# A change to a kernel

A Trainium2 kernel in Tile. Each change is traced through the code before it is run; then its result is given, and at the end why.

## The inputs

From the reference program:

~~~python
kernel_name = 'mk_conv_seq_d1_conv_nhwc256_79adce'
def setup_inputs(seed: int = 0):
    np.random.seed(seed)
    _w = jnp.asarray
    def _rec_inputs():
        import jax
        import jax.numpy as jnp
        _gk = jax.random.key(seed)
        x = -0.0002928 + 1 * jax.random.normal(jax.random.fold_in(_gk, 1), (4, 64, 64, 256), jnp.float32)
        return x
    x = _rec_inputs()
    def _L0_conv_setup():
        import jax, jax.numpy as jnp
        import numpy as np
        key = jax.random.key(seed)
        ks = jax.random.split(key, 8)
        B, W, H, C = (4, 64, 64, 256)
        C2 = C // 2
        s = 0.05
        x = jax.random.normal(ks[0], (B, W, H, C), dtype=jnp.float32)
        Wq = jax.random.normal(ks[1], (C, C2), dtype=jnp.float32) * s
        bq = jax.random.normal(ks[2], (C2,), dtype=jnp.float32) * s
        Wk = jax.random.normal(ks[3], (C, C2), dtype=jnp.float32) * s
        bk = jax.random.normal(ks[4], (C2,), dtype=jnp.float32) * s
        Wv = jax.random.normal(ks[5], (C, C), dtype=jnp.float32) * s
        bv = jax.random.normal(ks[6], (C,), dtype=jnp.float32) * s
        gamma = jnp.array([0.5], dtype=jnp.float32)
        return {'x': x, 'Wq': Wq, 'bq': bq, 'Wk': Wk, 'bk': bk, 'Wv': Wv, 'bv': bv, 'gamma': gamma}
    _L0_conv_all = _L0_conv_setup()
    _L0_conv_in = {k: v for k, v in _L0_conv_all.items() if k in ('Wq', 'bq', 'Wk', 'bk', 'Wv', 'bv', 'gamma', )}
    del _L0_conv_all
    return {
        "x": x,
        "L0_conv_Wq": _L0_conv_in["Wq"],
        "L0_conv_bq": _L0_conv_in["bq"],
        "L0_conv_Wk": _L0_conv_in["Wk"],
        "L0_conv_bk": _L0_conv_in["bk"],
        "L0_conv_Wv": _L0_conv_in["Wv"],
        "L0_conv_bv": _L0_conv_in["bv"],
        "L0_conv_gamma": _L0_conv_in["gamma"],
    }
~~~

## The kernel

This version passes the check below.

~~~python
from contextlib import ExitStack
from itertools import cycle
import concourse.bass as bass
import concourse.tile as tile
from concourse import mybir
from concourse.masks import make_identity
from concourse._compat import with_exitstack
F32 = mybir.dt.float32
F32R = mybir.dt.float32r
I32 = mybir.dt.int32
AF = mybir.ActivationFunctionType
ALU = mybir.AluOpType
AX = mybir.AxisListType
PSUM = bass.MemoryType.PSUM
DRAM = bass.MemoryType.DRAM
@with_exitstack
def kernel_body(
    ctx: ExitStack,
    tc: tile.TileContext,
    x: bass.AP,
    wq: bass.AP,
    bq: bass.AP,
    wk: bass.AP,
    bk: bass.AP,
    wv: bass.AP,
    bv: bass.AP,
    gamma: bass.AP,
    out: bass.AP,
):
    nc = tc.nc
    B, W, H, C = x.shape
    P = 128
    N = W * H
    C2 = C // 2
    NM = N // P
    KC = C // P
    NI = NM // 2
    Z_LOW, Z_HIGH = 2.0**-60, 2.0**80
    assert (C, C2, N, KC) == (256, P, 4096, 2)
    def columns(t, nb):
        return t.rearrange("b w h c -> b (w h c)").rearrange(
            "b (a s g f) -> b g a s f", a=P, s=2, f=nb
        )
    XB = 256
    xv, ov = columns(x, XB), columns(out, XB)
    const = ctx.enter_context(tc.tile_pool(name="const", bufs=1))
    def load_x(pool, b, g):
        t = pool.tile([P, 2, XB], F32, tag="x", name=f"x_{b}_{g}")
        nc.sync.dma_start(t, xv[b, g])
        return t
    ident = const.tile([P, P], F32, name="ident")
    make_identity(nc, ident)
    ones = const.tile([P, P], F32, name="ones")
    nc.vector.memset(ones, 1.0)
    wqk_sb = const.tile([P, KC, 2 * C2], F32, name="wqk_sb")
    nc.scalar.dma_start(wqk_sb[:, :, :C2], wq.rearrange("(k p) d -> p k d", p=P))
    nc.scalar.dma_start(wqk_sb[:, :, C2:], wk.rearrange("(k p) d -> p k d", p=P))
    wv_sb = const.tile([P, KC, C], F32, name="wv_sb")
    nc.scalar.dma_start(wv_sb, wv.rearrange("(k p) e -> p k e", p=P))
    bqk_sb = const.tile([P, 2 * C2], F32, name="bqk_sb")
    nc.scalar.dma_start(bqk_sb[:, :C2], bq.partition_broadcast(P))
    nc.scalar.dma_start(bqk_sb[:, C2:], bk.partition_broadcast(P))
    bv_sb = const.tile([P, KC], F32, name="bv_sb")
    for eh in range(KC):
        nc.scalar.dma_start(bv_sb[:, eh : eh + 1], bv[eh * P : (eh + 1) * P].unsqueeze(1))
    gam = const.tile([P, 1], F32, name="gam")
    nc.scalar.dma_start(gam, gamma.partition_broadcast(P))
    class Projection:
        def __init__(self, b, xpool, psum, xt_out, qk_out, v_out):
            self.b, self.xpool, self.psum = b, xpool, psum
            self.xt_out, self.qk_out, self.v_out = xt_out, qk_out, v_out
            self.xs, self.xt = {}, {}
        def load(self, g):
            if g < NI and g not in self.xs:
                self.xs[g] = load_x(self.xpool, self.b, g)
        def transposed(self, i):
            for g in range(i, i + 3):
                self.load(g)
            pool, tag = self.psum()
            tp = pool.tile([P, KC, 2, P], F32, tag=tag, name=f"xt_{self.b}_{i}")
            for k in range(KC):
                for s in range(2):
                    nc.tensor.transpose(
                        tp[:, k, s, :],
                        self.xs[i][:, s, k * P : (k + 1) * P],
                        ident,
                    )
            self.xt[i] = self.xt_out(i)
            nc.scalar.copy(self.xt[i], tp)
        def qk(self, i):
            pool, tag = self.psum()
            qk = pool.tile([P, 2, 2 * C2], F32, tag=tag, name=f"qk_{self.b}_{i}")
            for s in range(2):
                for k in range(KC):
                    nc.tensor.matmul(
                        qk[:, s, :],
                        self.xt[i][:, k, s, :],
                        wqk_sb[:, k, :],
                        start=(k == 0),
                        stop=(k == KC - 1),
                    )
            for dst, o in self.qk_out(i):
                w = dst.shape[2]
                nc.vector.tensor_tensor(
                    dst,
                    qk[:, :, o : o + w],
                    bqk_sb[:, o : o + w].unsqueeze(1).to_broadcast([P, 2, w]),
                    ALU.add,
                )
        def v(self, i):
            pool, tag = self.psum()
            vp = pool.tile([P, KC, C], F32, tag=tag, name=f"v_{self.b}_{i}")
            for eh in range(KC):
                for k in range(KC):
                    nc.tensor.matmul(
                        vp[:, eh, :],
                        wv_sb[:, k, eh * P : (eh + 1) * P],
                        self.xt[i][:, k].rearrange("p s a -> p (s a)"),
                        start=(k == 0),
                        stop=(k == KC - 1),
                    )
            to, bias, scale = self.v_out(i)
            for eh in range(KC):
                nc.scalar.activation(
                    to[:, eh, :],
                    vp[:, eh, :],
                    AF.Identity,
                    bias=bias[:, eh : eh + 1],
                    scale=scale,
                )
    NB = 256
    NJ = NB // P
    NG = N // NB
    NU = NM // 4
    STEPS = NG * NU
    LOOK = 3
    LAG = 1
    E = 2.0**-12
    UPPER = 1.0 - 2.0**-13
    again = const.tile([P, 1], I32, name="again")
    zall = const.tile([P, B * NG, NJ], F32, name="zall")
    bv4_sb = const.tile([P, KC], F32, name="bv4_sb")
    nc.scalar.mul(bv4_sb, bv_sb, 1.0 / E)
    with ExitStack() as fast:
        fast.enter_context(tc.manual_schedule())
        pool = lambda name, bufs, **kw: fast.enter_context(
            tc.tile_pool(name=name, bufs=bufs, **kw)
        )
        xpool, xtpool, qkv = pool("xpool", 3), pool("xtpool", LAG + 2), pool("qkv", 1)
        ppool, work, kpool = pool("ppool", 2), pool("work", 2), pool("kpool", 3)
        dram = pool("dram", 2, space=DRAM)
        ps_s = pool("ps_s", 2, space=PSUM)
        ps_o = pool("ps_o", 1, space=PSUM)
        ps_t = pool("ps_t", 1, space=PSUM)
        vh = qkv.tile([P, NM, C + 2], F32R, tag="vh", name="vh")
        vl = qkv.tile([P, NM, C + 2], F32R, tag="vl", name="vl")
        vd = qkv.tile([P, NM, C], F32R, tag="vd", name="vd")
        for t in (vh, vl):
            nc.vector.tensor_copy(t[:, :, C:], ones[:, : 2 * NM].rearrange("p (m t) -> p m t", t=2))
        images, qd, kf, units, loads, now = [], {}, {}, {}, {}, {}
        tags = cycle("ab")
        active = []
        def start(pieces):
            active.append(pieces)
            next(pieces)
        def proceed():
            for pieces in list(active):
                if next(pieces, StopIteration) is StopIteration:
                    active.remove(pieces)
        def image(b):
            def xt_out(i):
                return xtpool.tile([P, KC, 2, P], F32, tag="xt", name=f"xts_{b}_{i}")
            def qk_out(i):
                now["qk"] = work.tile([P, 2, 2 * C2], F32, tag="qk", name=f"qks_{b}_{i}")
                return ((now["qk"], 0),)
            def v_out(i):
                now["v4"] = work.tile([P, KC, C], F32, tag="v4", name=f"v4_{b}_{i}")
                return now["v4"], bv4_sb, 1.0 / E
            images.append(Projection(b, xpool, lambda: (ps_s, next(tags)), xt_out, qk_out, v_out))
            for g in range(NG):
                qd[b, g] = dram.tile([P, NJ, P], F32, tag=f"qd{g}", name=f"qd_{b}_{g}")
            for t in range(NU):
                kf[b, t] = dram.tile([P, 2, 2, 3 * P], F32R, tag=f"kf{t}", name=f"kf_{b}_{t}")
        def halved(f, x):
            h = f[:, :, 0, :]
            nc.scalar.activation(h, x, AF.Identity, scale=UPPER / 64)
            for j, s, op in ((1, -64.0, ALU.add), (2, 64.0 * (1.0 + E), ALU.subtract)):
                nc.vector.scalar_tensor_tensor(
                    f[:, :, j, :], h.bitcast(F32), s, x, ALU.mult, op
                )
        def project_qk(b, i):
            images[b].qk(i)
            x = now["qk"]
            for s in range(2):
                nc.sync.dma_start(qd[b, i // 2 + NG // 2 * s][:, i % 2, :], x[:, s, :C2])
            f = kpool.tile([P, 2, 3, P], F32R, tag="f", name=f"f_{b}_{i}", bufs=2)
            halved(f, x[:, :, C2:])
            nc.gpsimd.dma_start(kf[b, i // 2][:, i % 2], f.rearrange("p s j d -> p s (j d)"))
        def project_v(b, i):
            images[b].v(i)
            v4 = now["v4"]
            m = slice(2 * i, 2 * i + 2)
            h = vh[:, m, :C]
            nc.scalar.activation(h, v4, AF.Identity, scale=UPPER * E)
            for t, f in ((vl, 1.0 / E), (vd, 1.0 / E + 1.0)):
                nc.vector.scalar_tensor_tensor(
                    t[:, m, :C], h.bitcast(F32), -f, v4, ALU.mult, ALU.add
                )
        def load_q(b, g):
            t = work.tile([P, NJ, P], F32, tag="qr", name=f"qr_{b}_{g}")
            nc.sync.dma_start(t, qd[b, g])
            loads[b, "qr", g] = t
        def halve_q(b, g):
            t = work.tile([P, NJ, 3, P], F32R, tag="q", name=f"q_{b}_{g}")
            halved(t, loads.pop((b, "qr", g)))
            loads[b, "q", g] = t
        def load_k(b, u):
            if u < STEPS:
                t = kpool.tile([P, 4, 3, P], F32R, tag="k", name=f"k_{b}_{u}")
                nc.gpsimd.dma_start(t.rearrange("p (i s) f d -> p i s (f d)", s=2), kf[b, u % NU])
                loads[b, "k", u] = t
        def energy(b, u, k):
            g, t = divmod(u, NU)
            if k == 0:
                x = ppool.tile([P, 4, NB], F32, tag="x", name=f"x_{b}_{u}", bufs=3)
                y = ppool.tile([P, 4, NB], F32, tag="y", name=f"y_{b}_{u}")
                units[b, u] = x, y
            x, y = units[b, u]
            q, kt = loads[b, "q", g], loads[b, "k", u]
            sa = ps_s.tile([P, 2, NJ, P], F32, tag="a", name=f"sa_{b}_{u}_{k}")
            sb = ps_s.tile([P, 2, NJ, P], F32, tag="b", name=f"sb_{b}_{u}_{k}")
            for i in range(2):
                for to, f, first, last in ((sa, 0, True, False), (sa, 1, False, True), (sb, 2, True, True)):
                    nc.tensor.matmul(
                        to[:, i], kt[:, 2 * k + i, f, :], q[:, :, f, :], start=first, stop=last
                    )
            for to, sp, scale in ((x, sa, (1.0 + E) / E), (y, sb, -1.0 / E)):
                nc.scalar.activation(
                    to[:, 2 * k : 2 * k + 2, :],
                    sp.rearrange("p i j d -> p i (j d)"),
                    AF.Exp,
                    scale=scale,
                )
        def join(b, u):
            x, y = units[b, u]
            nc.vector.tensor_tensor(x, x, y, ALU.mult)
            units[b, u] = x
        def upper(b, u):
            h = ppool.tile([P, 4, NB], F32R, tag="h", name=f"h_{b}_{u}", bufs=3)
            nc.scalar.activation(h, units[b, u], AF.Identity, scale=UPPER)
            units[b, u] = units[b, u], h
        def halves(b, u):
            x, h = units[b, u]
            l = ppool.tile([P, 4, NB], F32R, tag="l", name=f"l_{b}_{u}")
            nc.vector.tensor_tensor(l, x, h.bitcast(F32), ALU.subtract)
            d = ppool.tile([P, 4, NB], F32R, tag="d", name=f"d_{b}_{u}")
            nc.vector.scalar_tensor_tensor(
                d, h.bitcast(F32), 1.0 + E, x, ALU.mult, ALU.subtract
            )
            units[b, u] = h, l, d
        def attend(b, u, j):
            g, t = divmod(u, NU)
            if t == j == 0:
                now["acc"] = [
                    ps_o.tile([P, C + 2], F32, tag=f"a{j}", name=f"a{j}_{b}_{g}")
                    for j in range(NJ)
                ]
                now["bb"] = ps_o.tile([P, NJ, C], F32, tag="bb", name=f"bb_{b}_{g}")
            h, l, d = units[b, u]
            a, bb = now["acc"][j], now["bb"]
            n = slice(j * P, (j + 1) * P)
            for out_, left, right in ((a, h, vh), (a, l, vl), (bb[:, j, :], d, vd)):
                for i in range(4):
                    m = 2 * t + i // 2 + NI * (i % 2)
                    nc.tensor.matmul(
                        out_,
                        left[:, i, n],
                        right[:, m, :],
                        start=(t == i == 0 and (left is h or left is d and j == 0)),
                        stop=(t == NU - 1 and i == 3 and left is not h),
                        skip_group_check=True,
                    )
            if t == NU - 1 and j == NJ - 1:
                now["o"] = work.tile([P, NJ, C], F32, tag="o", name=f"o_{b}_{g}")
                nc.scalar.copy(now["o"], bb)
        def whole(b, g):
            o = now["o"]
            for j in range(NJ):
                a = now["acc"][j]
                nc.vector.tensor_copy(zall[:, b * NG + g, j : j + 1], a[:, C : C + 1])
            for j in range(NJ):
                a = now["acc"][j]
                nc.vector.scalar_tensor_tensor(
                    o[:, j, :], a[:, :C], 1.0 + E, o[:, j, :], ALU.mult, ALU.add
                )
        def finish(b, g, o, xr):
            yield
            r = work.tile([P, NJ], F32, tag="r", name=f"r_{b}_{g}")
            nc.vector.reciprocal(r, zall[:, b * NG + g, :])
            nc.vector.tensor_tensor(r, r, gam.to_broadcast([P, NJ]), ALU.mult)
            for j in range(NJ):
                nc.scalar.activation(
                    o[:, j, :], o[:, j, :], AF.Identity, scale=r[:, j : j + 1]
                )
            yield
            yield
            tp = ps_t.tile([P, 2, NB], F32, tag="t", name=f"ot_{b}_{g}")
            for s in range(2):
                for j in range(NJ):
                    nc.tensor.transpose(
                        tp[:, s, j * P : (j + 1) * P], o[:, j, s * P : (s + 1) * P], ident
                    )
            yield
            nc.vector.tensor_tensor(xr, xr, tp, ALU.add)
            nc.gpsimd.dma_start(ov[b, g], xr)
        image(0)
        for b in range(B):
            pr = images[b]
            pr.transposed(0)
            for i in range(NI):
                if i + 1 < NI:
                    pr.transposed(i + 1)
                if i == NI - 1:
                    for k in range(2):
                        energy(b, 0, k)
                project_qk(b, i)
                if i == NI - 4:
                    load_q(b, 0)
                    load_k(b, 0)
                if i == NI - 3:
                    halve_q(b, 0)
                    load_k(b, 1)
                if i >= LAG:
                    project_v(b, i - LAG)
                proceed()
            load_k(b, 2)
            join(b, 0)
            upper(b, 0)
            for k in range(2):
                energy(b, 1, k)
            load_k(b, 3)
            for i in range(NI - LAG, NI):
                project_v(b, i)
            halves(b, 0)
            join(b, 1)
            upper(b, 1)
            for k in range(2):
                energy(b, 2, k)
            load_k(b, 4)
            for u in range(STEPS):
                g, t = divmod(u, NU)
                ahead = u + LOOK
                if ahead // NU + 1 < NG and ahead % NU == 3:
                    load_q(b, ahead // NU + 1)
                if u == STEPS - NU and b + 1 < B:
                    image(b + 1)
                if u >= STEPS - 2 and b + 1 < B:
                    images[b + 1].load(u - STEPS + 2)
                if t == NU - 3:
                    loads[b, "x", g] = load_x(xpool, b, g)
                for k in range(2):
                    if ahead < STEPS:
                        energy(b, ahead, k)
                    if k == 0 and u + 2 < STEPS:
                        join(b, u + 2)
                        upper(b, u + 2)
                load_k(b, ahead + 2)
                proceed()
                if u + 1 < STEPS:
                    halves(b, u + 1)
                if ahead // NU + 1 < NG and ahead % NU == 5:
                    halve_q(b, ahead // NU + 1)
                for j in range(NJ):
                    attend(b, u, j)
                if t == NU - 1:
                    whole(b, g)
                    start(finish(b, g, now["o"], loads.pop((b, "x", g))))
                proceed()
        while active:
            proceed()
    zs = const.tile([P, 1], F32, name="zs")
    zf = zall.rearrange("p n j -> p (n j)")
    ok = const.tile([P, B * NG * NJ], F32, name="ok")
    nc.vector.tensor_scalar(ok, zf, Z_LOW, None, ALU.is_ge)
    nc.vector.scalar_tensor_tensor(ok, zf, Z_HIGH, ok, ALU.is_le, ALU.mult)
    nc.vector.tensor_reduce(zs, ok, AX.X, ALU.min)
    nc.vector.tensor_scalar(zs, zs, 0.5, None, ALU.is_lt)
    with tc.tile_pool(name="ps_z", bufs=1, space=PSUM) as ps_z:
        zp = ps_z.tile([P, 1], F32, name="zp")
        nc.tensor.matmul(zp, ones, zs, start=True, stop=True)
        nc.vector.tensor_copy(again, zp)
    NB = 512
    NG = N // NB
    NJ = NB // P
    NP = NM // 2
    xg, og = columns(x, NB), columns(out, NB)
    with tc.If(nc.values_load(again[0:1, 0:1]) > 0), ExitStack() as general:
        pool = lambda name, bufs, **kw: general.enter_context(
            tc.tile_pool(name=name, bufs=bufs, **kw)
        )
        xpool, xtpool, qkv = pool("gx", 2), pool("gxt", 2), pool("gqkv", 1)
        ppool, work = pool("gp", NP + 2), pool("gw", 1)
        ps_s = pool("gs", 2, space=PSUM)
        ps_t = pool("gt", 2, space=PSUM)
        ps_o = pool("go", 1, space=PSUM)
        for b in range(B):
            pvT = qkv.tile([P, NM, C], F32, tag="pvT", name=f"gpvT_{b}")
            pq = qkv.tile([P, NM, P], F32, tag="pq", name=f"gpq_{b}")
            pk = qkv.tile([P, NM, P], F32, tag="pk", name=f"gpk_{b}")
            pqf = pq.rearrange("p j d -> p (j d)")
            pr = Projection(
                b,
                xpool,
                lambda: (ps_t, "t"),
                lambda i: xtpool.tile([P, KC, 2, P], F32, tag="xt", name=f"gxt_{b}_{i}"),
                lambda i: ((pq[:, i::NI, :], 0), (pk[:, i::NI, :], C2)),
                lambda i: (pvT[:, 2 * i : 2 * i + 2, :], bv_sb, 1.0),
            )
            for i in range(NI):
                pr.transposed(i)
                pr.qk(i)
                pr.v(i)
            for g in range(NG):
                ps = []
                mx = work.tile([P, 2, NB], F32, tag="mx", name=f"gmx_{b}_{g}")
                for t in range(NP):
                    sp = ps_s.tile([P, 2, NB], F32, tag="s", name=f"gs_{b}_{g}_{t}")
                    for h in range(2):
                        nc.tensor.matmul(
                            sp[:, h, :],
                            pk[:, 2 * t + h, :],
                            pqf[:, g * NB : (g + 1) * NB],
                            start=True,
                            stop=True,
                        )
                    p = ppool.tile([P, 2, NB], F32, tag="p", name=f"gp_{b}_{g}_{t}")
                    nc.scalar.copy(p, sp)
                    ps.append(p)
                    nc.vector.tensor_tensor(mx, mx if t else p, p, ALU.max)
                m1 = work.tile([P, NB], F32, tag="m1", name=f"gm1_{b}_{g}")
                nc.vector.tensor_tensor(m1, mx[:, 0, :], mx[:, 1, :], ALU.max)
                tp = ps_t.tile([P, NJ, P], F32, tag="t", name=f"gmt_{b}_{g}")
                for j in range(NJ):
                    nc.tensor.transpose(tp[:, j, :], m1[:, j * P : (j + 1) * P], ident)
                cm = work.tile([P, NJ], F32, tag="cm", name=f"gcm_{b}_{g}")
                nc.vector.tensor_reduce(cm, tp, AX.X, ALU.max)
                diag = work.tile([P, NJ, P], F32, tag="diag", name=f"gdiag_{b}_{g}")
                nc.vector.tensor_tensor(
                    diag,
                    ident.unsqueeze(1).to_broadcast([P, NJ, P]),
                    cm.unsqueeze(2).to_broadcast([P, NJ, P]),
                    ALU.mult,
                )
                sb = ps_t.tile([P, NB], F32, tag="t", name=f"gsb_{b}_{g}")
                nc.tensor.matmul(
                    sb, ones, diag.rearrange("p j n -> p (j n)"), start=True, stop=True
                )
                shift = work.tile([P, NB], F32, tag="shift", name=f"gshift_{b}_{g}")
                nc.vector.tensor_copy(shift, sb)
                ssum = work.tile([P, 2, NB], F32, tag="ssum", name=f"gssum_{b}_{g}")
                acc = [
                    ps_o.tile([P, NB], F32, tag=f"o{s}", name=f"go{s}_{b}_{g}")
                    for s in range(2)
                ]
                for t, p in enumerate(ps):
                    nc.vector.tensor_tensor(
                        p, p, shift.unsqueeze(1).to_broadcast([P, 2, NB]), ALU.subtract
                    )
                    nc.scalar.activation(p, p, AF.Exp)
                    if t == 0:
                        nc.vector.tensor_copy(ssum, p)
                    else:
                        nc.vector.tensor_tensor(ssum, ssum, p, ALU.add)
                    for h in range(2):
                        for s in range(2):
                            nc.tensor.matmul(
                                acc[s],
                                pvT[:, 2 * t + h, s * P : (s + 1) * P],
                                p[:, h, :],
                                start=(t == h == 0),
                                stop=(2 * t + h == NM - 1),
                            )
                xr = xpool.tile([P, 2, NB], F32, tag="xr", name=f"gxr_{b}_{g}")
                nc.sync.dma_start(xr, xg[b, g])
                nc.vector.tensor_tensor(ssum[:, 0, :], ssum[:, 0, :], ssum[:, 1, :], ALU.add)
                zb = ps_t.tile([P, NB], F32, tag="t", name=f"gzb_{b}_{g}")
                nc.tensor.matmul(zb, ones, ssum[:, 0, :], start=True, stop=True)
                r = work.tile([P, NB], F32, tag="r", name=f"gr_{b}_{g}")
                nc.vector.reciprocal(r, zb)
                for s in range(2):
                    y = work.tile([P, NB], F32, tag="y", name=f"gy_{b}_{g}_{s}")
                    nc.vector.scalar_tensor_tensor(y, r, gam, acc[s], ALU.mult, ALU.mult)
                    nc.vector.tensor_tensor(xr[:, s, :], xr[:, s, :], y, ALU.add)
                nc.sync.dma_start(og[b, g], xr)
_INS = [
    "x", "L0_conv_Wq", "L0_conv_bq", "L0_conv_Wk", "L0_conv_bk",
    "L0_conv_Wv", "L0_conv_bv", "L0_conv_gamma",
]
_OUT = (4, 64, 64, 256)
def kernel(**inputs):
    import numpy as _np
    import concourse.bacc as _bacc
    from concourse.bass_utils import run_bass_kernel_spmd as _run
    nc = _bacc.Bacc("TRN2", target_bir_lowering=False, num_devices=1)
    arrays, args = {}, []
    for name in _INS:
        a = _np.ascontiguousarray(inputs[name])
        arrays[f"in_{name}_dram"] = a
        args.append(
            nc.dram_tensor(
                f"in_{name}_dram", a.shape, mybir.dt.from_np(a.dtype), kind="ExternalInput"
            ).ap()
        )
    args.append(nc.dram_tensor("out_0_dram", _OUT, F32, kind="ExternalOutput").ap())
    with tile.TileContext(nc) as tc:
        kernel_body(tc, *args)
    r = _run(nc, [arrays], core_ids=[0])
    return r.results[0]["out_0_dram"]
~~~

## The check

Each version is built for the chip and then run in the instruction-level simulator with its race detector on. The run must end, and the outputs must be finite and agree with the reference within bounds. A version can fail by a data race, a semaphore race, a deadlock, NaN or inf, wrong values, a read of memory that it has not written, or a refusal by the build. The simulator fills memory that was never written with NaN and refuses most reads of bytes that still belong to an earlier tile. Tile gives a tile its slot at its first write; tiles of one tag take their slots in the order in which the code first writes them, while other ready work may be reordered; a deadlock over slots is found when the kernel is built.

## Change 1, to the kernel above

~~~diff
--- before.py
+++ after.py
@@ -74,7 +74,7 @@
             if g < NI and g not in self.xs:
                 self.xs[g] = load_x(self.xpool, self.b, g)
         def transposed(self, i):
-            for g in range(i, i + 3):
+            for g in range(i, i + 2):
                 self.load(g)
             pool, tag = self.psum()
             tp = pool.tile([P, KC, 2, P], F32, tag=tag, name=f"xt_{self.b}_{i}")
@@ -134,7 +134,6 @@
     NU = NM // 4
     STEPS = NG * NU
     LOOK = 3
-    LAG = 1
     E = 2.0**-12
     UPPER = 1.0 - 2.0**-13
     again = const.tile([P, 1], I32, name="again")
@@ -146,7 +145,7 @@
         pool = lambda name, bufs, **kw: fast.enter_context(
             tc.tile_pool(name=name, bufs=bufs, **kw)
         )
-        xpool, xtpool, qkv = pool("xpool", 3), pool("xtpool", LAG + 2), pool("qkv", 1)
+        xpool, xtpool, qkv = pool("xpool", 3), pool("xtpool", 3), pool("qkv", 1)
         ppool, work, kpool = pool("ppool", 2), pool("work", 2), pool("kpool", 3)
         dram = pool("dram", 2, space=DRAM)
         ps_s = pool("ps_s", 2, space=PSUM)
@@ -158,7 +157,8 @@
         for t in (vh, vl):
             nc.vector.tensor_copy(t[:, :, C:], ones[:, : 2 * NM].rearrange("p (m t) -> p m t", t=2))
         images, qd, kf, units, loads, now = [], {}, {}, {}, {}, {}
-        tags = cycle("ab")
+        energies = cycle((ps_s, tag) for tag in "ab")
+        outputs = cycle([(ps_o, "a0"), (ps_o, "a1"), (ps_o, "bb"), (ps_t, "t")])
         active = []
         def start(pieces):
             active.append(pieces)
@@ -176,7 +176,7 @@
             def v_out(i):
                 now["v4"] = work.tile([P, KC, C], F32, tag="v4", name=f"v4_{b}_{i}")
                 return now["v4"], bv4_sb, 1.0 / E
-            images.append(Projection(b, xpool, lambda: (ps_s, next(tags)), xt_out, qk_out, v_out))
+            images.append(Projection(b, xpool, lambda: next(now["banks"]), xt_out, qk_out, v_out))
             for g in range(NG):
                 qd[b, g] = dram.tile([P, NJ, P], F32, tag=f"qd{g}", name=f"qd_{b}_{g}")
             for t in range(NU):
@@ -313,40 +313,39 @@
             yield
             nc.vector.tensor_tensor(xr, xr, tp, ALU.add)
             nc.gpsimd.dma_start(ov[b, g], xr)
+        def begin(b, i):
+            if i == 8:
+                load_q(b, 0)
+            if i == 9:
+                halve_q(b, 0)
+            if 8 <= i <= 10:
+                load_k(b, i - 8)
+            if i >= 10:
+                energy(b, (i - 10) // 2, i % 2)
+            if i in (12, 14):
+                join(b, i // 2 - 6)
+            if i in (13, 15):
+                upper(b, i // 2 - 6)
+                load_k(b, i // 2 - 3)
         image(0)
         for b in range(B):
             pr = images[b]
-            pr.transposed(0)
-            for i in range(NI):
+            if b == 0:
+                now["banks"] = energies
+                pr.transposed(0)
+                pr.transposed(1)
+                project_qk(b, 0)
+            for i in range(1, NI):
+                if i == 3:
+                    now["banks"] = outputs
                 if i + 1 < NI:
                     pr.transposed(i + 1)
-                if i == NI - 1:
-                    for k in range(2):
-                        energy(b, 0, k)
+                begin(b, i)
                 project_qk(b, i)
-                if i == NI - 4:
-                    load_q(b, 0)
-                    load_k(b, 0)
-                if i == NI - 3:
-                    halve_q(b, 0)
-                    load_k(b, 1)
-                if i >= LAG:
-                    project_v(b, i - LAG)
+                project_v(b, i - 1)
                 proceed()
-            load_k(b, 2)
-            join(b, 0)
-            upper(b, 0)
-            for k in range(2):
-                energy(b, 1, k)
-            load_k(b, 3)
-            for i in range(NI - LAG, NI):
-                project_v(b, i)
             halves(b, 0)
-            join(b, 1)
-            upper(b, 1)
-            for k in range(2):
-                energy(b, 2, k)
-            load_k(b, 4)
+            project_v(b, NI - 1)
             for u in range(STEPS):
                 g, t = divmod(u, NU)
                 ahead = u + LOOK
@@ -354,8 +353,15 @@
                     load_q(b, ahead // NU + 1)
                 if u == STEPS - NU and b + 1 < B:
                     image(b + 1)
-                if u >= STEPS - 2 and b + 1 < B:
-                    images[b + 1].load(u - STEPS + 2)
+                if u >= STEPS - 3 and b + 1 < B:
+                    now["banks"] = energies
+                    if u == STEPS - 3:
+                        images[b + 1].load(0)
+                    elif u == STEPS - 2:
+                        images[b + 1].transposed(0)
+                    else:
+                        images[b + 1].transposed(1)
+                        project_qk(b + 1, 0)
                 if t == NU - 3:
                     loads[b, "x", g] = load_x(xpool, b, g)
                 for k in range(2):
~~~

### Trace

1. Hunks in order.
- `transposed` prefetches x for `range(i, i + 2)`: tag "x" of `xpool` (3 slots) and of `gx` (2 slots).
- `LAG` is removed; `xtpool` stays at 3 slots.
- `tags` becomes two cycles: `energies` over `ps_s` "a", "b" (2 slots each), `outputs` over `ps_o` "a0", "a1", "bb" and `ps_t` "t" (1 slot each).
- `Projection` takes its PSUM tile from `next(now["banks"])`.
- New `begin(b, i)` moves `load_q`, `halve_q`, `load_k` 0..4, `energy` 0..2, `join`, `upper` into trips 8..15; the loop runs i = 1..15.
- The last steps of image b run `load(0)`, `transposed(0)`, `transposed(1)`, `project_qk(b + 1, 0)`.

Constants: NM=32, NI=16, NG=16, NU=8, STEPS=128.

2. The cycles. `itertools.cycle` stores the items of the generator, so `energies` repeats. `now["banks"]` is set at b=0 before the first `transposed`, and at u=125 before the next image's. From i=3 `energy` alone uses `ps_s` until u=125.

3. PSUM space. Projection tiles are 2·2·128, 2·256 and 2·256 fp32, 2 KiB each. "a0" and "a1" held 258 fp32 = 1032 B, padded to a bank; now the tag maximum is 2048 B, still one bank. Total 4 + 3 + 1 = 8 banks, unchanged. SBUF pools keep their tags and counts.

4. Are the borrowed banks free at i=3? `whole(b-1, 15)` reads a0 and a1 at u=127, and `nc.scalar.copy(now["o"], bb)` frees bb. `finish` is driven thus: `start` reaches yield 1; `proceed()` at the end of u=127 runs the reciprocal part; i=1 passes the bare yield; i=2 runs the transposes into `tp`; i=3's `proceed()` runs `tensor_tensor(xr, xr, tp, ALU.add)`. So "t" is still live during the body of i=3. That body takes three tiles: `transposed(4)` a0, `qk(3)` a1, `v(2)` bb. "t" comes fourth, at i=4, after the add. For later images the phase matters: i=3..14 take 36 tiles, i=15 takes 2, `project_v(b, 15)` 1, total 39, and 39 mod 4 = 3. The phase therefore shifts. For b=1, `outputs` starts at index 3, which is (ps_t, "t"): `transposed(4)` at i=3 of b=1 asks for "t" while `ot_0_15` holds its only slot.

5. Following that. `ot_0_15` is released after its reader, the VectorE add, which the code issues in `proceed()` at the end of i=3, after the request. Order in i=3 of b=1:
- `transposed(4)`: TensorE transposes into "t", needing the release; then ScalarE `nc.scalar.copy(self.xt[i], tp)`.
- `project_qk(1, 3)`: TensorE matmuls into a0, VectorE `tensor_tensor` bias add reading them, `halved` on ScalarE and VectorE.
- `project_v(1, 2)`: TensorE, ScalarE, VectorE `scalar_tensor_tensor` twice.
- `proceed()`: VectorE add reading `ot_0_15`.

Does the add depend by data on anything after the blocked transposes? No: it needs `xr` (loaded at u=125) and `tp` (written at i=2). So if ready work were reordered, the add could run first. The section sits under `tc.manual_schedule()`, whose rules are not printed. With queues in code order: the Trainium skill, "PSUM — Partial Sum Buffer", states that VectorE's queue is strict FIFO and that matmuls start and complete in program order. The add then stands behind the bias add of `qk(3)`, which waits for the matmuls of `qk(3)`, which stand behind the transposes of `transposed(4)`, which wait for the add. That is a closed cycle.

6. Recount of `finish`. Its yields: Y1 at the top, Y2 and Y3 after the scaling, Y4 after the transposes. `start`: to Y1. Proceed at the end of u=127: to Y2. i=1: to Y3. i=2: transposes, to Y4. i=3: add and store. This confirms step 4. Recount of `outputs`: `if i + 1 < NI` is true up to i=14, so 12 trips × 3 = 36; i=15 has `project_qk` and `project_v(14)`, 2; then `project_v(b, NI - 1)`, 1. 39 stands, and `outputs` is built once outside the b loop. For b=2 the start index is 78 mod 4 = 2: bb, "t", a0, so `qk(3)` itself takes "t" and its bias add precedes the releasing add on VectorE. For b=3 the start is 1: `v(2)` takes "t", and the VectorE ops of `project_v` precede the add. All three later images meet the same inversion.

7. u=125: `load(0)` then `load_x(b, 15)` (t=5); the tile of g=14 was released by its store near u=121. u=126: `transposed(0)` loads x1: live are x0, xr, x1. u=127: `transposed(1)` loads x2 into x0's slot, freed by the transposes of u=126. i=1: x3 follows x1; i=2: x4 follows x2; i=3: x5 follows x3. The narrower `range(i, i + 2)` leaves the room for xr; no wait points forward.

8. xt slots. At trip i, `transposed(i+1)` writes while xt[i-1] and xt[i] are live; xt[i-2] was last read by `project_v` at trip i-1. Three suffice. At u=126, 127 the tiles xt0, xt1 of the next image take slots released long before.

9. DRAM reads before writes. `load_q(b, 0)` reads `qd[b, 0]`, written with s=0 at i=0, 1. `load_k(b, u)` reads `kf[b, u]`, written at i=2u, 2u+1: u=0..2 at trips 8..10 need i ≤ 5; trip 13 gives 6−3 = 3 (needs 7); trip 15 gives 7−3 = 4 (needs 9). Later `load_k(b, 5)` at u=0 follows i=11. `image(b + 1)` at u=120 precedes all uses, so `project_qk(b + 1, 0)` writes fresh tiles.

10. `begin` indices. energy: i=10,11 unit 0; 12,13 unit 1; 14,15 unit 2. `join` at 12 → unit 0, at 14 → unit 1; `upper` at 13 → 0, at 15 → 1. Tag "k", 3 slots: k3 at trip 13 follows k0's last reader at 11; k4 at 15 follows k1's at 13. Tag "y", 2 slots: at i=14 `energy(b, 2, 0)` needs y0, freed by `join` at 12. Tags "x" and "h" have 3. `halves(b, 0)` finds the pair left by `upper`. The main loop's first `join(b, 2)` and `halves(b, 1)` match this state.

11. v and accumulation. `project_v(b, 0)` first runs at i=1, after every `attend` of the former image, so `vh`, `vl`, `vd` are overwritten after their reads. Written-bits: `attend` opens a0 and a1 with `start` on `left is h`, and bb on j=0, which clears the whole bank, so j=1 overwrites; projection leftovers do no harm. Projection groups sharing a bank run one after the other. In the general path `gx` now holds x_i and x_{i+1} in 2 slots, each load waiting only on earlier transposes.

12. Weighing. No race, unwritten read or value fault was found. The one fault is the single slot of "t" requested at b=1, i=3 ahead of the instruction that releases it. It rests on code order being kept under `manual_schedule`; reordering of ready work would dissolve it. The phase shift of 39 mod 4 puts the request before the release in three images. The forecast is a slot deadlock, found when the kernel is built.

Verdict before the run: it deadlocks (chance of passing: 24 in 100).

### Result

The version deadlocked.

~~~text
DeadlockException: Deadlock detected!
Tile xt_1_4_8316 (needed by I-8317, InstMatmult from kernel.py::83) is waiting for a slot of tag 't' of pool 'ps_t' (bufs=1); all of that tag's slots are held by ot_0_15_8309.
If the tiles on a line above must be live at the same time, raise bufs= for their tag or give some of them another tag.
  line 521, in kernel: with tile.TileContext(nc) as tc:
~~~

## Trying a fix

Steps 4 and 5 found this fault. The message's `xt_1_4` is the tile that `transposed(4)` requests at b=1, i=3 from tag 't' of `ps_t` (bufs=1), held by `ot_0_15`. Each image needs its rotation to restart at "a0", so that "t" comes fourth.

~~~diff
--- before.py
+++ after.py
@@ -159,5 +159,5 @@
         images, qd, kf, units, loads, now = [], {}, {}, {}, {}, {}
         energies = cycle((ps_s, tag) for tag in "ab")
-        outputs = cycle([(ps_o, "a0"), (ps_o, "a1"), (ps_o, "bb"), (ps_t, "t")])
+        outputs = [(ps_o, "a0"), (ps_o, "a1"), (ps_o, "bb"), (ps_t, "t")]
         active = []
         def start(pieces):
@@ -338,5 +338,5 @@
             for i in range(1, NI):
                 if i == 3:
-                    now["banks"] = outputs
+                    now["banks"] = cycle(outputs)
                 if i + 1 < NI:
                     pr.transposed(i + 1)
~~~

A new cycle at i=3 gives "a0", "a1" and "bb" to that trip in every image; "t" is requested at i=4, after the add that frees `ot`. Tags, slots and the 8 banks stay as they were. Image 0 keeps its order, and later images now repeat it. The remaining risk is a fault in the moved energies or the tail projection that the deadlock hid; the recount of their slots and DRAM reads finds none. Chance of passing: 90 in 100.

The patched version passed the check.

The run confirms that restarting the rotation clears the deadlock and that the moved energies and tail projection hid no further fault; the patched version was not run on a chip. The patch cures the fault and takes back no part of the change. "Each image needs its rotation to restart" is too strong: finishing the pending `finish` pieces before i=3 would also free "t" in time.

## Why change 1 failed

A new tile of a one-slot tag waits until the holder's last reader has run, so that reader must be able to run without the new tile. The message shows the wait for the slot and names its holder; that the slot comes free only after the holder's last reader follows from how Tile releases a tile. The code-order path in step 5 is likely the one that closed the cycle; the message names no reader.

Before the change the projections drew from `ps_s`, and in the fast path only `finish` used "t".

On a chip. The build stops while the instructions are being ordered, so no program exists and nothing reaches a chip.

The trace in hindsight. The forecast of a slot deadlock was right. Step 4 decided it with 39 mod 4 = 3, and step 6 confirmed that the releasing add comes at the end of i=3.

Steps 5 and 12 rested on the unprinted rules of `tc.manual_schedule()`. The result settles that the add was not moved ahead of the request; the exact chain through `qk(3)` is not in the message. The further inversions of step 6 (b=2, 78 mod 4 = 2; b=3, 117 mod 4 = 1) recount correctly, but the build stopped before it could show them. The patched version has none of them, because every image starts its rotation at "a0".

To carry over. When a change lends a one-slot tag to a second user through a cycle that persists across outer trips, count the draws per outer trip modulo the cycle length. For every resulting phase, check that the former holder's last reader, deferred pieces included, can run without the new tile. Where code order is kept, it has that freedom if it is written before the new tile's first write; where ready work may be reordered, a reader written later can still run first if it depends on nothing that waits for the new tile.
